# A change to a kernel

A Trainium2 kernel in raw Bass. Each change is traced through the code before it is run; then its result is given, and at the end why.

## The inputs

The reference program's inputs, by name, type and shape:

~~~text
x: float32 [32, 256, 128]
adj: float32 [32, 256, 256]
L0_gnn_w_se: float32 [3, 128]
L0_gnn_b_se: float32 [3]
L0_gnn_conv1_w: float32 [128, 128, 1]
L0_gnn_bn1_g: float32 [128]
L0_gnn_bn1_b: float32 [128]
L0_gnn_bn1_m: float32 [128]
L0_gnn_bn1_v: float32 [128]
L0_gnn_conv2_w: float32 [128, 128, 17]
L0_gnn_bn2_g: float32 [128]
L0_gnn_bn2_b: float32 [128]
L0_gnn_bn2_m: float32 [128]
L0_gnn_bn2_v: float32 [128]
L0_gnn_w_msg: float32 [128, 128]
L0_gnn_b_msg: float32 [128]
L0_gnn_w_ih: float32 [384, 256]
L0_gnn_b_ih: float32 [384]
L0_gnn_w_hh: float32 [384, 128]
L0_gnn_b_hh: float32 [384]
L0_ffn_gate_w: float32 [128, 16]
L0_ffn_gate_b: float32 [16]
L0_ffn_w1: float32 [16, 128, 256]
L0_ffn_w2: float32 [16, 128, 256]
L0_ffn_w3: float32 [16, 256, 128]
L1_gnn_W_t: float32 [128, 128]
L1_gnn_b_t: float32 [128]
L1_gnn_W_h: float32 [128, 128]
L1_gnn_theta: float32 [128, 128]
L1_ffn_gate_w: float32 [128, 8]
L1_ffn_gate_b: float32 [8]
L1_ffn_w1: float32 [8, 128, 512]
L1_ffn_b1: float32 [8, 512]
L1_ffn_w2: float32 [8, 512, 128]
L1_ffn_b2: float32 [8, 128]
L2_gnn_W_rel: float32 [128, 128]
L2_gnn_b_rel: float32 [128]
L2_gnn_W_root: float32 [128, 128]
L2_gnn_ln_gamma: float32 [128]
L2_gnn_ln_beta: float32 [128]
L2_ffn_W_fx: float32 [512, 128]
L2_ffn_b_fx: float32 [512]
L2_ffn_W_x: float32 [512, 128]
L2_ffn_b_x: float32 [512]
L2_ffn_W_slice: float32 [64, 64]
L2_ffn_b_slice: float32 [64]
L2_ffn_temperature: float32 [1, 8, 1, 1]
L2_ffn_hy_in_w: float32 [1168, 512]
L2_ffn_hy_conv_w: float32 [640, 3]
L2_ffn_hy_conv_b: float32 [640]
L2_ffn_hy_dt_bias: float32 [8]
L2_ffn_hy_A_log: float32 [8]
L2_ffn_hy_D: float32 [8]
L2_ffn_hy_fcD_w: float32 [8, 512]
L2_ffn_hy_norm_w: float32 [512]
L2_ffn_hy_out_w: float32 [512, 512]
L2_ffn_out_w: float32 [128, 512]
L2_ffn_out_b: float32 [128]
L3_gnn_Wq: float32 [128, 128]
L3_gnn_Wk: float32 [128, 128]
L3_gnn_Wv: float32 [128, 128]
L3_gnn_Wo: float32 [128, 128]
L3_gnn_bo: float32 [128]
L3_ffn_ln1_w: float32 [128]
L3_ffn_ln2_w: float32 [128]
L3_ffn_wq: float32 [128, 128]
L3_ffn_wk: float32 [64, 128]
L3_ffn_wv: float32 [64, 128]
L3_ffn_wo: float32 [128, 128]
L3_ffn_router_w: float32 [8, 128]
L3_ffn_w1: float32 [8, 341, 128]
L3_ffn_w2: float32 [8, 128, 341]
L3_ffn_w3: float32 [8, 341, 128]
~~~

## The kernel

This version passes the check below. Parts that the changes do not touch are left out, as marked.

~~~python
from contextlib import ExitStack
import numpy as np
import concourse.bass as bass
from concourse import mybir
F32 = mybir.dt.float32
F32R = mybir.dt.float32r
BF16 = mybir.dt.bfloat16
I32 = mybir.dt.int32
U32 = mybir.dt.uint32
ALU = mybir.AluOpType
ACT = mybir.ActivationFunctionType
AX = mybir.AxisListType
# ... lines 13 to 19 left out
TURNS = GRAPHS * NODES // TURN
# ... lines 21 to 85 left out
    for _ in range(4):
# ... lines 87 to 122 left out
def phase_gnn0(nc, c):
# ... lines 124 to 133 left out
    by_parity = "p (n two) -> p two n"
    with ExitStack() as ctx:
        def sb(name, shape):
            return ctx.enter_context(nc.sbuf_tensor("g0_" + name, shape, F32))
# ... lines 138 to 141 left out
        def sbr(name, shape):
            return ctx.enter_context(nc.sbuf_tensor("g0_" + name, shape, F32R))
# ... lines 144 to 164 left out
        hT_ps, hT_ready = sem("hT_ps"), sem("hT_ready")
# ... lines 166 to 182 left out
        route = Route(nc, c, "ffn0", c.moe, ctx, B[2], B[2], B[2])
        with nc.Block() as block:
# ... lines 185 to 215 left out
            def _(v):
# ... lines 217 to 264 left out
                def turn(t, par, first, last):
# ... lines 266 to 300 left out
                    if not first:
                        route.vector_shift(v, t - 1, 1 - par, before)
# ... lines 303 to 306 left out
                    halves = hT[par][:].rearrange(by_parity, two=2)
# ... lines 308 to 315 left out
                    v.scalar_tensor_tensor(q[:], B[1][:], scale2, beside[:].rearrange("p two n -> p (two n)"), ALU.mult, ALU.add).then_inc(xpre_ready, 1)
# ... lines 317 to 332 left out
                route.vector_shift(v, TURNS - 1, 1, TURNS)
# ... lines 334 to 339 left out
            def _(a):
                def evac_hT(t, par):
                    a.wait_ge(hT_ps, t + 1)
                    a.activation(hT[par][:], B[0][:], ACT.Copy).then_inc(hT_ready, 1)
# ... lines 344 to 348 left out
                def turn(t, par, first, last):
# ... lines 350 to 353 left out
                    rows = B[1][:].rearrange("p (g n two) -> p two g n", g=2, two=2)
                    for two in range(2):
                        ins = a.activation(c1[:, two, :, SIDE:SIDE + HALF], rows[:, two, :, :], ACT.Relu, bias=shift1, scale=scale1)
# ... lines 357 to 386 left out
                    a.activation(xconv[:].rearrange(by_parity, two=2), q[:].rearrange("p (two n) -> p two n", two=2), ACT.Relu, bias=shift2).then_inc(xconv_ready, 1)
# ... lines 388 to 399 left out
            def _(pe):
# ... lines 401 to 412 left out
                def turn(t, par, first, last):
                    hTp = hT[par]
                    pe.wait_ge(hT_ready, t + 1)
# ... lines 416 to 500 left out
MOE = {
    "ffn0": Experts(16, 256, 2, True),
    "ffn1": Experts(8, 512, 1, False, capacity=int(np.ceil(1.25 * TILES * P / 8))),
    "ffn3": Experts(8, 341, 2, True, eps=1e-9),
# ... lines 505 to 515 left out
LAYOUT["ffn3"] = Layout(ln2=(P, 1), **moe_fields(MOE["ffn3"]))
def phase_moe(nc, c, name):
    m, L = MOE[name], LAYOUT[name]
    w = {n: L.view(c.block[name], n) for n in L.at}
    r = c.moe
# ... lines 521 to 523 left out
def moe_state(nc, c, name, m, r, ctx):
    def sb(n, shape, dt=F32):
        return ctx.enter_context(nc.sbuf_tensor(f"{name}_{n}", shape, dt))
# ... lines 527 to 534 left out
class Route:
    def __init__(self, nc, c, name, r, ctx, rows_bank, logits_bank, rank_bank, in_phase=True, depth=2):
# ... lines 537 to 539 left out
        self.src = c.X1 if name == "ffn3" else c.X
# ... lines 541 to 543 left out
        def sb(n, shape, dt=F32):
            return ctx.enter_context(nc.sbuf_tensor(f"{name}_r_{n}", shape, dt))
# ... lines 546 to 559 left out
        (self.zeroed, self.filled, self.upto_ready, self.merged, self.squared, self.joined, self.rms, self.var_ready,
         self.rstd_ready, self.shift_ready, self.h_ready, self.hT_ps, self.hT_ready, self.logits_ps,
         self.logits_in, self.top_ready, self.shifted, self.first_eq, self.first_ready, self.hot_first, self.left_ready,
         self.second_top, self.second_eq, self.second_weighed, self.second_ready, self.hot_second, self.chosen_ready, self.exp_ready,
         self.den_ready, self.pair_sum, self.pair_eps, self.pair_inv, self.rank_ps, self.counted, self.used_ready,
         self.picked, self.slots_ready, self.inside_ready, self.kept_ready, self.routed) = (sem(n) for n in (
             "zeroed filled upto_ready merged squared joined rms var_ready "
             "rstd_ready shift_ready h_ready hT_ps hT_ready logits_ps "
             "logits_in top_ready shifted first_eq first_ready hot_first left_ready "
             "second_top second_eq second_weighed second_ready hot_second chosen_ready exp_ready "
             "den_ready pair_sum pair_eps pair_inv rank_ps counted used_ready "
             "picked slots_ready inside_ready kept_ready routed").split())
# ... lines 572 to 609 left out
    def vector_shift(self, v, t, par, now):
        m, w = self.m, self.w
        wait_past(v, self.scattered[par], 16 // self.depth * TT * m.top * (t - par))
        v.tensor_scalar(self.h[par][:, :, D], w["token"][:, ds(t * TT, TT)], 0.0, None, ALU.add)
        v.wait_ge(self.rstd_ready, now)
        v.scalar_tensor_tensor(self.shift[:], self.mean[:], -1.0, self.rstd[:], ALU.mult, ALU.mult).then_inc(self.shift_ready, 1)
    def vector_first(self, v, t, par, now):
        w = self.w
        v.wait_ge(self.logits_ps, now)
        if "gate_b" in w:
            v.tensor_tensor(self.left[:], self.of_tiles(self.logits_bank), self.experts_(w["gate_b"]), ALU.add).then_inc(self.logits_in, 1)
        else:
            v.tensor_scalar(self.left[:], self.of_tiles(self.logits_bank), 1.0, None, ALU.mult).then_inc(self.logits_in, 1)
        v.wait_ge(self.logits_in, now)
# ... lines 624 to 629 left out
        first = self.h[par][:, :, D + 1]
# ... lines 631 to 677 left out
    def vector_places(self, v, t, par, now):
# ... lines 679 to 683 left out
        v.tensor_tensor(self.places[:], places, self.hot[:], ALU.mult).then_inc(self.picked, 1)
        v.wait_ge(self.picked, now)
# ... lines 686 to 718 left out
        for par in range(self.depth):
            g.wait_ge(self.scattered[par], 16 * TT * self.m.top * (TURNS // self.depth))
    def scalar_rows(self, a, t, par, waited=False):
# ... lines 722 to 730 left out
    def scalar_hT(self, a, t):
        a.wait_ge(self.hT_ps, t + 1)
        wait_past(a, self.logits_ps, t)
        if "ln2" in self.w:
            a.activation(self.hT[:], self.rows_bank[:], ACT.Copy, scale=self.w["ln2"]).then_inc(self.hT_ready, 1)
        else:
            a.activation(self.hT[:], self.rows_bank[:], ACT.Copy).then_inc(self.hT_ready, 1)
    def scalar_exp(self, a, t):
        m = self.m
        if m.eps or m.top == 1:
            a.wait_ge(self.shifted, t + 1)
            ins = a.activation(self.probs[:], self.logits[:], ACT.Exp)
        if m.top > 1:
            a.wait_ge(self.second_top, t + 1)
            wait_past(a, self.routed, t)
            ins = a.activation(self.second[:], self.key[:], ACT.Exp)
        ins.then_inc(self.exp_ready, 1)
    def tensor_hT(self, pe, t, par):
        pe.wait_ge(self.h_ready, t + 1)
        wait_past(pe, self.hT_ready, t)
        if self.rows_bank is self.rank_bank:
            wait_past(pe, self.picked, t)
        elif self.rows_bank is self.logits_bank:
            wait_past(pe, self.logits_in, t)
# ... lines 755 to 757 left out
    def tensor_logits(self, pe, t):
        E = self.m.count
        pe.wait_ge(self.hT_ready, t + 1)
        wait_past(pe, self.picked if self.logits_bank is self.rank_bank else self.logits_in, t)
# ... lines 762 to 764 left out
    def tensor_rank(self, pe, t):
# ... lines 766 to 769 left out
        wait_past(pe, self.picked, t)
# ... lines 771 to 776 left out
def moe_table(nc, c, name, m, w, r):
    E, B = m.count, c.bank
    with ExitStack() as ctx:
        def sb(n, shape, dt=F32):
            return ctx.enter_context(nc.sbuf_tensor(f"{name}_t_{n}", shape, dt))
# ... lines 782 to 787 left out
        expert, number, first, limit, past, local = (sb(n, [P, 2]) for n in "expert number first limit past local".split())
# ... lines 789 to 859 left out
def moe_experts(nc, c, name, m, w, r):
    E, NCH, B = m.count, m.chunks, c.bank
    Q = 4
    QUADS = m.tiles // Q
# ... lines 864 to 868 left out
    with ExitStack() as ctx:
        def sb(n, shape, dt=F32):
            return ctx.enter_context(nc.sbuf_tensor(f"{name}_e_{n}", shape, dt))
# ... lines 872 to 903 left out
        with nc.Block() as block:
            @block.sync
            def _(sp):
# ... lines 907 to 915 left out
                every_turn(sp, load, QUADS)
            @block.gpsimd
            def _(g):
# ... lines 919 to 925 left out
                every_turn(g, scatter, QUADS)
                for par in range(2):
                    g.wait_ge(scattered[par], 16 * Q * (QUADS // 2))
            @block.vector
            def _(v):
# ... lines 931 to 980 left out
                every_turn(v, quad, QUADS)
                results(QUADS - 1, 1)
            @block.scalar
            def _(a):
# ... lines 985 to 1023 left out
                every_turn(a, quad, QUADS)
            @block.tensor
            def _(pe):
# ... lines 1027 to 1070 left out
                every_turn(pe, quad, QUADS)
                for k in range(LAG):
                    second_product(*unit_before(QUADS, 0, k, LAG))
def moe_combine(nc, c, name, m, w, r):
    ends = name == c.order[-1]
    with ExitStack() as ctx:
        def sb(n, shape, dt=F32):
            return ctx.enter_context(nc.sbuf_tensor(f"{name}_c_{n}", shape, dt))
# ... lines 1079 to 1140 left out
def phase_gnn1(nc, c):
# ... lines 1142 to 1146 left out
    with ExitStack() as ctx:
        def sb(n, shape, dt=F32):
            return ctx.enter_context(nc.sbuf_tensor(f"g1_{n}", shape, dt))
# ... lines 1150 to 1162 left out
        h_ready, hT_ps, hT_ready = sem("h_ready"), sem("hT_ps"), sem("hT_ready")
# ... lines 1164 to 1166 left out
        route = Route(nc, c, "ffn1", c.moe, ctx, B[4], B[4], B[6], depth=4)
        def routed(t):
            return not isinstance(t, int) or t >= 2
        with nc.Block() as block:
# ... lines 1171 to 1188 left out
            def _(v):
# ... lines 1190 to 1202 left out
                def turn(t, four, last):
# ... lines 1204 to 1208 left out
                    if not first:
                        route.vector_shift(v, t - 1, (four + 3) % 4, counted(v, t))
# ... lines 1211 to 1234 left out
                route.vector_shift(v, TURNS - 1, 3, TURNS)
# ... lines 1236 to 1241 left out
            def _(a):
# ... lines 1243 to 1248 left out
                def evac_hT(t, par):
                    a.wait_ge(hT_ps, t + 1)
                    a.activation(hT[par][:], B[0][:], ACT.Copy).then_inc(hT_ready, 1)
# ... lines 1252 to 1294 left out
            def _(pe):
                mm = pe.matmul
                def to_features(t):
                    pe.wait_ge(h_ready, t + 1)
                    wait_past(pe, hT_ready, t)
# ... lines 1300 to 1302 left out
                def front(t, par):
                    pe.wait_ge(hT_ready, t + 1)
# ... lines 1305 to 1340 left out
def phase_gnn2(nc, c):
# ... lines 1342 to 1347 left out
    with ExitStack() as ctx:
        def sb(n, shape, dt=F32):
            return ctx.enter_context(nc.sbuf_tensor(f"g2_{n}", shape, dt))
        def sem(n):
            return c.sem(f"g2_{n}")
        both = [sb(f"both{i}", [P, TT, D]) for i in range(2)]
# ... lines 1354 to 1361 left out
        hT_ps, hT_ready, agg_ps, agg_ready = sem("hT_ps"), sem("hT_ready"), sem("agg_ps"), sem("agg_ready")
        conv_ps, biased, x_sum = sem("conv_ps"), sem("biased"), sem("x_sum")
        with nc.Block() as block:
# ... lines 1365 to 1402 left out
            def _(a):
# ... lines 1404 to 1418 left out
                def turn(t, par, first, last):
                    a.wait_ge(hT_ps, t + 1)
                    a.activation(hT[par][:], B[4 * par][:], ACT.Copy).then_inc(hT_ready, 1)
# ... lines 1422 to 1428 left out
            def _(pe):
                mm = pe.matmul
                def front(t, par):
                    pe.wait_ge(h_ready, t + 1)
                    wait_past(pe, hT_ready, t - 1)
# ... lines 1434 to 1443 left out
                def conv(t, par):
                    wait_past(pe, x_sum, t - 1)
                    pe.wait_ge(hT_ready, t + 1)
# ... lines 1447 to 1467 left out
def phase_ffn2(nc, c):
# ... lines 1469 to 1486 left out
    with ExitStack() as ctx:
        def sb(n, shape, dt=F32):
            return ctx.enter_context(nc.sbuf_tensor(f"f2_{n}", shape, dt))
# ... lines 1490 to 1518 left out
        (setup, filled, differ_ready, wx_ready, fused_ps, fused, a_exp, h_ready, hT_ps, hT_ready, ph_ps, ph_ready, lg_ps,
# ... lines 1520 to 1523 left out
         otT_ready, pm_ps, pm_ready, swT_ps, swT_ready, fin_ps, biased, x_sum) = (sem(n) for n in (
             "setup filled differ_ready wx_ready fused_ps fused a_exp h_ready hT_ps hT_ready ph_ps ph_ready lg_ps "
# ... lines 1526 to 1530 left out
        with nc.Block() as block:
# ... lines 1532 to 1707 left out
            def _(a):
                a.activation(neg_a[:], w["a_log"], ACT.Exp).then_inc(a_exp, 1)
                def evac_hT(t):
                    a.wait_ge(hT_ps, t + 1)
                    a.activation(hT[:], B[0][:], ACT.Copy).then_inc(hT_ready, 1)
# ... lines 1713 to 1789 left out
            def _(pe):
# ... lines 1791 to 1797 left out
                def lg_piece(t, k):
                    if k == 0:
                        pe.wait_ge(hT_ready, t + 1)
                    wait_past(pe, sw_ready, t * TT + k - 1)
                    mm(LG[k % 2][:], hT[:, k * P:(k + 1) * P], logit_w[:], start=True, stop=True).then_inc(lg_ps, 1)
                def swT_piece(t, par, k, pm_turns=None):
                    if k == 0:
                        pe.wait_ge(hT_ready, t + 2 if pm_turns is None else t + 1)
# ... lines 1806 to 1823 left out
                def tail_p(t, more):
                    pe.wait_ge(otT_ready, t + 1)
                    for g in range(2):
                        if g == 1:
                            pe.wait_ge(hT_ready, t + 3 if more else TURNS)
# ... lines 1829 to 1944 left out
def phase_gnn3(nc, c):
# ... lines 1946 to 1949 left out
    NH, VW, QUADS = 8, 32, 4
    MISC, T_BANK, PV, S = (B[0][:], (B[1][:], B[6][:]), B[7][:], [B[i][:] for i in range(2, 6)])
    with ExitStack() as ctx:
        def sb(n, shape, dt=F32):
            return ctx.enter_context(nc.sbuf_tensor(f"{name}_{n}", shape, dt))
# ... lines 1955 to 1967 left out
        (fill, h_ready, bo_added, hT_ps, hT_ready, q_ps, q_ready, k_ps, k_ready, v_ps, v_ready, sc_ps, low_ready, exp_ready,
         pt_ps, pt_ready, pv_ps, oe_ready, oT_ps, rsum_ready, on_ready, onT_ps, onT_ready, fin_ps, x_sum) = (sem(n) for n in (
             "fill h_ready bo_added hT_ps hT_ready q_ps q_ready k_ps k_ready v_ps v_ready sc_ps low_ready exp_ready "
             "pt_ps pt_ready pv_ps oe_ready oT_ps rsum_ready on_ready onT_ps onT_ready fin_ps x_sum").split())
        def quad_before(t, par, q, first, do):
            if q > 0:
                do(t, par, q - 1)
            elif not first:
                do(t - 1, 1 - par, QUADS - 1)
        with nc.Block() as block:
            @block.sync
            def _(sp):
                def load(t, par, first, last):
                    if not first:
                        wait_past(sp, pt_ready, (t - 1) * 4 * QUADS)
# ... lines 1983 to 1994 left out
            def _(v):
# ... lines 1996 to 2000 left out
                def scores_low(t, q):
                    n = t * QUADS + q
                    v.wait_ge(sc_ps, n + 1)
                    for j in range(4):
                        v.tensor_reduce(low[q % 2][:, j, :], S[j].rearrange("p (q k) -> p q k", q=2), AX.X, ALU.min).then_inc(low_ready, 1)
                def evac_T(t, par, q, units):
                    n = t * QUADS + q
                    g = q // 2
                    if q == 0 and units[0] == 0:
                        v.wait_ge(adj_ready[par], 8 * (t - par) + 16)
                    if units[0] == 0:
                        wait_past(v, pv_ps, n - 1)
                    for j in units:
                        v.wait_ge(pt_ps, 4 * n + j + 1)
                        v.scalar_tensor_tensor(probT[q % 2][:, j, :, :], adj[par][:, 2 * g:2 * g + 2, :], 1e-6,
                                               T_BANK[j % 2].rearrange("p (k q) -> p k q", k=2), ALU.add, ALU.mult).then_inc(pt_ready, 1)
                def evac_hT(t):
                    v.wait_ge(hT_ps, t + 1)
                    wait_past(v, v_ps, t)
                    v.tensor_copy(hT[:], MISC).then_inc(hT_ready, 1)
                def norm_o(t, parity):
                    v.wait_ge(oT_ps, 2 * t + parity + 1)
                    part = MISC.rearrange("p (k i d) -> p k i d", k=TT, d=32)
                    v.reciprocal(rsum[:, parity, :, :], part[:, :, :, HD_G]).then_inc(rsum_ready, 1)
                    v.wait_ge(rsum_ready, 2 * t + parity + 1)
                    v.tensor_tensor(on[:].rearrange("p k (i d) -> p k i d", d=HD_G)[:, :, parity::2, :],
                                    part[:, :, :, 0:HD_G],
                                    rsum[:, parity, :, :, None].broadcast_to([P, TT, 4, HD_G]), ALU.mult).then_inc(on_ready, 1)
                def new_rows(t):
                    v.wait_ge(fin_ps, t + 1)
                    v.wait_ge(bo_added, t + 1)
                    rows_ = ds(t * TT, TT)
                    then(v, v.tensor_tensor(c.X[:, rows_, :], tiles4(MISC), c.X[:, rows_, :], ALU.add), x_sum, t + 1)
                    for k in range(TT):
                        at = ds(t * TT + k, 1)
                        v.bn_stats(c.ST[:, at, :], c.X[:, at, :])
                def tail(t, q):
                    if q in (1, 2):
                        norm_o(t, q - 1)
                    if q == 3:
                        new_rows(t)
                evac_hT(0)
                def turn(t, par, first, last):
                    for q in range(QUADS):
                        scores_low(t, q)
                        quad_before(t, par, q, first, lambda *at: evac_T(*at, (0, 1)))
# ... lines 2047 to 2050 left out
                        quad_before(t, par, q, first, lambda *at: evac_T(*at, (2, 3)))
                every_turn(v, turn)
                evac_T(TURNS - 1, 1, QUADS - 1, (0, 1, 2, 3))
                for q in range(QUADS):
                    tail(TURNS - 1, q)
            @block.scalar
            def _(a):
# ... lines 2058 to 2062 left out
                def evac_k(t, par):
                    a.wait_ge(k_ps, t + 1)
                    a.activation(kT[par][:], MISC, ACT.Copy).then_inc(k_ready, 1)
# ... lines 2066 to 2069 left out
                def exp(t, q):
                    n = t * QUADS + q
                    wait_past(a, pt_ps, 4 * (n - 1))
                    for j in range(4):
                        a.wait_ge(low_ready, 4 * n + j + 1)
                        for qt in range(2):
                            ins = a.activation(prob[q % 2][:, j, qt, :], S[j][:, qt * NODES:qt * NODES + NODES], ACT.Exp,
                                               bias=low[q % 2][:, j, qt:qt + 1], scale=-1.0)
                        ins.then_inc(exp_ready, 1)
                def evac_o(t, par, q):
                    n = t * QUADS + q
                    g, parity = q // 2, q % 2
                    a.wait_ge(pv_ps, n + 1)
                    if g == 0:
                        wait_past(a, oT_ps, 2 * t - 1 + parity)
                    a.activation(oe[parity][:, g * NODES:(g + 1) * NODES], PV[:, 0:NODES], ACT.Copy).then_inc(oe_ready, 1)
                def evac_onT(t):
                    a.wait_ge(onT_ps, t + 1)
                    a.activation(onT[:], MISC, ACT.Copy).then_inc(onT_ready, 1)
# ... lines 2089 to 2102 left out
                def turn(t, par, first, last):
                    for q in range(QUADS):
                        exp(t, q)
                        if q >= 2:
                            evac_o(t, par, q - 2)
                        elif not first:
                            evac_o(t - 1, 1 - par, q + 2)
# ... lines 2110 to 2116 left out
                        if q == 2 and not first:
                            evac_onT(t - 1)
# ... lines 2119 to 2121 left out
                evac_o(TURNS - 1, 1, 2)
                evac_o(TURNS - 1, 1, 3)
                evac_onT(TURNS - 1)
            @block.tensor
            def _(pe):
# ... lines 2127 to 2133 left out
                def q_proj(t):
                    pe.wait_ge(hT_ready, t + 1)
# ... lines 2136 to 2140 left out
                def v_proj(t):
                    pe.wait_ge(k_ready, t + 1)
# ... lines 2143 to 2146 left out
                def scores(t, par, q):
                    n = t * QUADS + q
                    g, parity = q // 2, q % 2
                    if q == 0:
                        pe.wait_ge(q_ready, t + 1)
                        pe.wait_ge(k_ready, t + 1)
# ... lines 2153 to 2160 left out
                def turn_T(t, par, q, units):
                    n = t * QUADS + q
# ... lines 2163 to 2170 left out
                def product_v(t, par, q):
                    n = t * QUADS + q
                    g, parity = q // 2, q % 2
                    pe.wait_ge(pt_ready, 4 * n + 4)
                    if q == 0:
                        pe.wait_ge(v_ready, t + 1)
                    wait_past(pe, oe_ready, n)
                    for kt in range(2):
                        for j in range(4):
                            ins = mm(PV[32 * j:32 * j + 32, 0:NODES], vv[par][:, 2 * g + kt, 2 * j + parity, :],
                                     probT[q % 2][:, j, kt, :], start=(kt == 0), stop=(kt == 1), skip_group_check=True)
                    ins.then_inc(pv_ps, 1)
                def outputs_T(t, parity, end=0):
                    pe.wait_ge(oe_ready, t * QUADS + 3 + parity)
                    if parity == 0 and end == 2:
                        pe.wait_ge(x_sum, t)
                    elif parity == 0 and end == 1:
# ... lines 2188 to 2190 left out
                    elif end:
                        pe.wait_ge(on_ready, 2 * t + 1)
                    else:
                        pe.wait_ge(k_ready, t + 3)
# ... lines 2195 to 2197 left out
                def tokens_T(t):
                    pe.wait_ge(on_ready, 2 * t + 2)
                    for k in range(TT):
                        ins = pe.transpose(MISC[:, k * P:(k + 1) * P], on[:, k, :], c.ident[:])
                    ins.then_inc(onT_ps, 1)
                def final(t):
                    pe.wait_ge(onT_ready, t + 1)
                    for k in range(TT):
                        ins = mm(MISC[:, k * P:(k + 1) * P], onT[:, k * P:(k + 1) * P], w["wo"], start=True, stop=True)
                    ins.then_inc(fin_ps, 1)
# ... lines 2208 to 2212 left out
                def turn(t, par, first, last):
                    for q in range(QUADS):
# ... lines 2215 to 2217 left out
                        if not first:
                            if q in (1, 2):
                                outputs_T(t - 1, q - 1, 1 if last else 0)
                            if q == 3:
                                final(t - 1)
                        quad_before(t, par, q, first, lambda *at: turn_T(*at, (0, 1)))
                        if q >= 2:
                            product_v(t, par, q - 2)
                        elif not first:
                            product_v(t - 1, 1 - par, q + 2)
# ... lines 2228 to 2235 left out
                        if q == 2 and not first:
                            tokens_T(t - 1)
                every_turn(pe, turn)
                turn_T(TURNS - 1, 1, QUADS - 1, (0, 1, 2, 3))
                product_v(TURNS - 1, 1, 2)
                product_v(TURNS - 1, 1, 3)
                outputs_T(TURNS - 1, 0, 2)
                outputs_T(TURNS - 1, 1, 2)
                tokens_T(TURNS - 1)
                final(TURNS - 1)
def phase_att3(nc, c):
    name = "att3"
    L, W = LAYOUT[name], c.block[name]
    w = {n: L.view(W, n) for n in L.at}
    NH, QUADS = 4, 2
    M0, M1, T_BANK, PV = c.bank[0][:], c.bank[1][:], c.bank[6][:], c.bank[7][:]
    S = [c.bank[i][:] for i in range(2, 6)]
# ... lines 2253 to 2259 stand in the diff
        def sem(n):
            return c.sem(f"{name}_{n}")
        h, hT = sb("h", [P, TT, D]), sb("hT", [P, TURN])
        qT = [sb(f"qT{i}", [P, TURN]) for i in range(2)]
        kT = [sb(f"kT{i}", [P, TURN]) for i in range(2)]
        vv = [sb(f"v{i}", [P, TT, NH, HD_A]) for i in range(2)]
        low = [sb(f"low{i}", [P, 4, 2]) for i in range(2)]
        prob = [sb(f"prob{i}", [P, 4, WIDTH]) for i in range(2)]
        probT = [sb(f"probT{i}", [P, 4, WIDTH]) for i in range(2)]
        sums, rsum = [sb(f"sums{i}", [P, TT, NH]) for i in range(2)], sb("rsum", [P, TT, NH])
        oe, on, onT, t1 = sb("oe", [P, TURN]), sb("on", [P, TT, D]), sb("onT", [P, TURN]), sb("t1", [P, TURN])
        mean_sq, rs2, scale2, shift2 = (sb(n, [P, TILES]) for n in ("mean_sq", "rs2", "scale2", "shift2"))
        far16, ident16 = sb("far16", [P, P], BF16), sb("ident16", [P, P], BF16)
        (once, square_ready, rs2_ready, rows_scaled, h_ready, hT_ps, hT_ready, q_ps, q_ready, k_ps, k_ready, v_ps, v_ready,
         rope, sc_ps, low_ready, exp_ready, pt_ps, pt_ready, pv_ps, oe_ready, oT_ps, rsum_ready, on_ready, onT_ps, onT_ready,
         fin_ps, x1_ready, x_sum) = (sem(n) for n in (
# ... lines 2276 to 2282 stand in the diff
            elif not first:
                do(t - 1, 1 - par, QUADS - 1)
        def since(t, turns):
            return not (isinstance(t, int) and t < turns)
        with nc.Block() as block:
            @block.gpsimd
            def _(g):
                route.pool_begin(g)
                g.wait_ge(square_ready, 1)
                g.tensor_tensor(rs2[:], mean_sq[:], c.minus_half[:], ALU.pow).then_inc(rs2_ready, 1)
                def turn(t, par, first, last):
                    if since(t, 2):
                        route.pool_rstd(g, t - 2)
                    if since(t, 3):
# ... lines 2297 to 2304 left out
            def _(v):
# ... lines 2306 to 2319 left out
                def rope_into(t, n, ps, scale, out):
                    v.wait_ge(ps, t + 1)
                    def two(ap):
                        return ap.rearrange("p (g n) -> p g n", g=2)
                    wide = [w[x][:, None, :].broadcast_to([P, 2, NODES]) for x in ("cos", "sin")]
                    v.scalar_tensor_tensor(two(t1[:]), two(M0), scale, wide[0], ALU.mult, ALU.mult)
                    then(v, v.scalar_tensor_tensor(two(M1), two(M1), scale, wide[1], ALU.mult, ALU.mult), rope, n + 1)
                    return v.tensor_tensor(out, M1, t1[:], ALU.add)
                def rope_q(t, par):
                    rope_into(t, t * 2, q_ps, -HD_A ** -0.5, qT[par][:]).then_inc(q_ready, 1)
                def rope_k(t, par):
                    rope_into(t, t * 2 + 1, k_ps, 1.0, kT[par][:]).then_inc(k_ready, 1)
                def scores_low(t, q):
                    n = t * QUADS + q
                    v.wait_ge(sc_ps, n + 1)
                    for j in range(4):
                        for qt, (c0, keys) in enumerate(SPAN):
                            ins = v.tensor_reduce(low[q][:, j, qt:qt + 1], S[j][:, c0:c0 + keys], AX.X, ALU.min)
                        ins.then_inc(low_ready, 1)
                def evac_T(t, par, q, j):
                    n = t * QUADS + q
                    if (1 - q, j) in ACT_T:
                        return
                    v.wait_ge(pt_ps, 4 * n + j + 1)
                    wait_past(v, pv_ps, n - 1)
                    v.tensor_copy(probT[q][:, j, :], T_BANK[:, 0:WIDTH]).then_inc(pt_ready, 1)
                def norm_o(t, par):
                    v.wait_ge(oT_ps, t + 1)
                    v.reciprocal(rsum[:], sums[par][:]).then_inc(rsum_ready, 1)
                    v.wait_ge(rsum_ready, t + 1)
                    v.tensor_tensor(on[:].rearrange("p k (i d) -> p k i d", d=HD_A), M1.rearrange("p (k i d) -> p k i d", k=TT, d=HD_A),
                                    rsum[:, :, :, None].broadcast_to([P, TT, NH, HD_A]), ALU.mult).then_inc(on_ready, 1)
                def new_rows(t):
                    v.wait_ge(fin_ps, t + 1)
                    v.wait_ge(x1_ready, t + 1)
                    rows_ = ds(t * TT, TT)
                    then(v, v.tensor_tensor(c.X1[:, rows_, :], tiles4(M0), c.X1[:, rows_, :], ALU.add), x_sum, t + 1)
                    v.tensor_tensor(c.X[:, rows_, :], c.X[:, rows_, :], c.X1[:, rows_, :], ALU.add)
                    for k in range(TT):
                        at = ds(t * TT + k, 1)
                        ins = v.bn_stats(c.ST[:, at, :], c.X1[:, at, :])
                    ins.then_inc(route.rows_in, 1)
                rope_q(0, 0)
                rope_k(0, 0)
                def turn(t, par, first, last):
# ... lines 2365 to 2402 stand in the diff
                norm_o(TURNS - 1, 1)
                new_rows(TURNS - 1)
                route.vector_second(v, TURNS - 3, TURNS - 2)
                route.vector_chosen(v, TURNS - 3, TURNS - 2)
                route.vector_places(v, TURNS - 3, 1, TURNS - 2)
                route.vector_gates(v, TURNS - 3, TURNS - 2)
                for t in (TURNS - 2, TURNS - 1):
                    route.vector_stats(v, t, t + 1)
                    route.vector_shift(v, t, t % 2, t + 1)
# ... lines 2412 to 2417 left out
            def _(a):
# ... lines 2419 to 2429 left out
                def evac_hT(t):
                    a.wait_ge(hT_ps, t + 1)
                    wait_past(a, v_ps, t)
                    a.activation(hT[:], M0, ACT.Copy, scale=w["ln1"]).then_inc(hT_ready, 1)
# ... lines 2434 to 2436 left out
                def exp(t, par, q, j):
                    n = t * QUADS + q
                    a.wait_ge(low_ready, 4 * n + j + 1)
                    wait_past(a, pt_ps, 4 * (n - 2) + j + 1)
                    for qt, (c0, keys) in enumerate(SPAN):
                        ins = a.activation(prob[q][:, j, c0:c0 + keys], S[j][:, c0:c0 + keys], ACT.Exp,
                                           bias=low[q][:, j, qt:qt + 1], scale=-1.0,
                                           accum_out=sums[par][:, 2 * q + qt, j:j + 1])
                    ins.then_inc(exp_ready, 1)
                def evac_T(t, par, q, j):
                    n = t * QUADS + q
                    a.wait_ge(pt_ps, 4 * n + j + 1)
                    wait_past(a, pv_ps, n - 1)
                    a.activation(probT[q][:, j, :], T_BANK[:, 0:WIDTH], ACT.Copy).then_inc(pt_ready, 1)
                def evac_o(t, q):
                    a.wait_ge(pv_ps, t * QUADS + q + 1)
                    if q == 0:
                        wait_past(a, oT_ps, t)
                    a.activation(oe[:, q * NODES:(q + 1) * NODES], PV[:, 0:NODES], ACT.Copy).then_inc(oe_ready, 1)
                def evac_onT(t):
                    a.wait_ge(onT_ps, t + 1)
                    a.activation(onT[:], M0, ACT.Copy).then_inc(onT_ready, 1)
                a.wait_ge(rows_scaled, 1)
                rows_h(0)
                evac_hT(0)
                evac_v(0, 0)
                rows_h(1)
                rows_x1(0)
                def turn(t, par, first, last):
# ... lines 2466 to 2504 stand in the diff
                route.scalar_exp(a, TURNS - 3)
                for t in (TURNS - 2, TURNS - 1):
                    route.scalar_rows(a, t, t % 2)
                    route.scalar_hT(a, t)
                    route.scalar_exp(a, t)
            @block.tensor
            def _(pe):
                mm = pe.matmul
                def to_features(t):
                    pe.wait_ge(h_ready, t + 1)
                    wait_past(pe, v_ready, t)
                    wait_past(pe, x_sum, t - 2)
                    for k in range(TT):
                        ins = pe.transpose(M0[:, k * P:(k + 1) * P], h[:, k, :], c.ident[:])
                    ins.then_inc(hT_ps, 1)
                def q_proj(t):
# ... lines 2521 to 2527 stand in the diff
                def k_proj(t):
                    pe.wait_ge(q_ready, t + 1)
                    mm(M0, w["wk"], hT[:], start=True, stop=True)
                    mm(M1, w["wk_rot"], hT[:], start=True, stop=True).then_inc(k_ps, 1)
                def v_proj(t):
                    pe.wait_ge(k_ready, t + 1)
                    for k in range(TT):
                        ins = mm(M0[:, k * P:(k + 1) * P], hT[:, k * P:(k + 1) * P], w["wv"], start=True, stop=True)
                    ins.then_inc(v_ps, 1)
                def scores(t, par, q):
                    n = t * QUADS + q
                    if q == 0:
                        pe.wait_ge(q_ready, t + 1)
                        pe.wait_ge(k_ready, t + 1)
# ... lines 2542 to 2552 left out
                def turn_T(t, par, q, j):
                    n = t * QUADS + q
                    pe.wait_ge(exp_ready, 4 * n + j + 1)
                    wait_past(pe, pt_ready, 4 * n + j)
                    for qt, kt, col in BLOCKS:
                        src = SPAN[qt][0] + kt * P
                        ins = pe.transpose(T_BANK[:, col:col + P], prob[q][:, j, src:src + P], c.ident[:])
                    ins.then_inc(pt_ps, 1)
                def product_v(t, par, q):
                    n = t * QUADS + q
                    pe.wait_ge(pt_ready, 4 * n + 4)
                    if q == 0:
                        pe.wait_ge(v_ready, t + 1)
                    wait_past(pe, oe_ready, n)
                    for kt in range(2):
                        for j in range(4):
                            cols, src = (slice(0, NODES), probT[q][:, j, 0:NODES]) if kt == 0 else (slice(P, NODES), probT[q][:, j, NODES:WIDTH])
                            ins = mm(PV[32 * j:32 * j + 32, cols], vv[par][:, 2 * q + kt, j, :], src,
                                     start=(kt == 0), stop=(kt == 1), skip_group_check=True)
                    ins.then_inc(pv_ps, 1)
# ... lines 2573 to 2583 stand in the diff
                def tokens_T(t, end=False):
                    pe.wait_ge(on_ready, t + 1)
                    if end:
                        pe.wait_ge(x_sum, t)
                    else:
                        pe.wait_ge(v_ready, t + 3)
                    for k in range(TT):
                        ins = pe.transpose(M0[:, k * P:(k + 1) * P], on[:, k, :], c.ident[:])
                    ins.then_inc(onT_ps, 1)
                def final(t):
                    pe.wait_ge(onT_ready, t + 1)
                    for k in range(TT):
                        ins = mm(M0[:, k * P:(k + 1) * P], onT[:, k * P:(k + 1) * P], w["wo"], start=True, stop=True)
                    ins.then_inc(fin_ps, 1)
                to_features(0)
                q_proj(0)
                k_proj(0)
                v_proj(0)
                pe.wait_ge(once, 1)
# ... lines 2603 to 2645 stand in the diff
                product_v(TURNS - 1, 1, 0)
                product_v(TURNS - 1, 1, 1)
                outputs_T(TURNS - 1, True)
                tokens_T(TURNS - 1, True)
                final(TURNS - 1)
                route.tensor_rank(pe, TURNS - 3)
                for t in (TURNS - 2, TURNS - 1):
                    route.tensor_hT(pe, t, t % 2)
                    route.tensor_logits(pe, t)
                    route.tensor_rank(pe, t)
PHASES = {"gnn0": phase_gnn0, "gnn1": phase_gnn1, "gnn2": phase_gnn2,
          "ffn2": phase_ffn2,
          "gnn3": phase_gnn3, "att3": phase_att3}
PHASES.update({n: (lambda nc, c, n=n: phase_moe(nc, c, n)) for n in MOE})
def program(nc, dram, order):
    with ExitStack() as ctx:
        c = Core()
        c.order, c.dram = order, dram
        c.adjT, c.adj = (dram[n].rearrange("(t k p) n -> t p k n", p=P, k=4) for n in ("adjT", "adj"))
        def sb(name, shape, dt=F32):
            return ctx.enter_context(nc.sbuf_tensor(name, shape, dt))
        c.sem = lambda name: ctx.enter_context(nc.semaphore(name))
# ... lines 2668 to 2683 left out
        c.bank = [ctx.enter_context(nc.psum_tensor(f"bank{i}", [P, 512], F32)) for i in range(8)]
# ... lines 2685 to 2716 left out
        for k, name in enumerate(order):
            if name == "att3":
                c.X1 = sb("X1", [P, TILES, D])
            c.src = c.X1 if name == "ffn3" else c.X
            nxt = order[k + 1] if k + 1 < len(order) else None
            if nxt in MOE:
                c.moe, c.moe_memory = Core(), ExitStack()
                moe_state(nc, c, nxt, MOE[nxt], c.moe, c.moe_memory)
# ... lines 2725 to 2750 left out
def layout_arrays(inp):
# ... lines 2752 to 2756 left out
    out["gnn0"] = dict(
        conv1=a["conv1_w"][:, :, 0].T, conv2=a["conv2_w"].transpose(1, 2, 0), w_se=a["w_se"].T, b_se=a["b_se"],
        bn=np.stack([a[f"bn{l}_{k}"] for l in (1, 2) for k in "gbmv"], 1), w_msg=a["w_msg"].T, b_msg=rows(a["b_msg"]),
        w_ih=a["w_ih"].reshape(3, D, 2, D).transpose(3, 2, 0, 1), w_hh=a["w_hh"].reshape(3, D, D).transpose(2, 0, 1),
        b_ih=a["b_ih"].reshape(3, D).T, b_hh=a["b_hh"].reshape(3, D).T)
    for name, prefix in (("ffn0", "L0_ffn_"), ("ffn1", "L1_ffn_")):
        a, m = of(prefix), MOE[name]
        first = np.concatenate([a["w1"], a["w2"]], 2) if m.gated else a["w1"]
# ... lines 2765 to 2774 left out
    for k in range(2):
        diagonal[k * SL:(k + 1) * SL, k * SL:(k + 1) * SL] = a["W_slice"].T
# ... lines 2777 to 2781 left out
    out["ffn2"] = dict(
        w_fx=a["W_fx"].T, b_fx=rows(a["b_fx"]), w_x=chunks(a["W_x"]), b_x=a["b_x"].reshape(KC, P).T, w_slice=diagonal,
        b_slice=rows(np.tile(a["b_slice"], HEADS2)), temp=rows(a["temperature"]), in_w=chunks(a["hy_in_w"].T),
        conv_x=chunks(conv[:IN2]), convb_x=cb[:IN2].reshape(KC, P).T,
        conv_bc=conv[IN2:].reshape(2, NS2, TAPS2).transpose(1, 0, 2), convb_bc=cb[IN2:].reshape(2, NS2).T,
        dt_bias=rows(np.tile(a["hy_dt_bias"], 2)), a_log=rows(np.tile(a["hy_A_log"], 2)), skip=rows(a["hy_D"]),
        fcd=chunks(a["hy_fcD_w"].T), norm_w=rows(a["hy_norm_w"]), hy_out=chunks(a["hy_out_w"].T),
        out_w=chunks(a["out_w"].T), out_b=rows(a["out_b"]),
# ... lines 2790 to 2793 left out
    out["gnn3"] = dict(wq=a["Wq"].T, wk=a["Wk"].T, wv=a["Wv"].T, qmask=head * np.float32(-HD_G ** -0.5), wo=a["Wo"].T,
# ... lines 2795 to 2803 left out
    out["att3"] = dict(
        ln1=a["ln1_w"], wq=a["wq"].T, wq_rot=a["wq"].T[:, turned], wk=a["wk"].T[:, kv], wk_rot=a["wk"].T[:, kv[turned]],
        wv=a["wv"].T[:, kv], cos=np.cos(angle), sin=np.sin(angle) * np.where(d < HD_A // 2, -1, 1)[:, None],
        far=far, wo=a["wo"].T)
    m = MOE["ffn3"]
    second = np.zeros((m.count, 3 * P, D), np.float32)
    second[:, 0:m.hidden] = a["w2"].transpose(0, 2, 1)
    first = np.zeros((D, m.count, 2, m.padded), np.float32)
    for k, part in enumerate((a["w1"], a["w3"])):
        first[:, :, k, 0:m.hidden] = part.transpose(2, 0, 1)
    out["ffn3"] = dict(ln2=a["ln2_w"], gate_w=a["router_w"].T, w1=first,
                       w3=second.reshape(m.count, m.chunks, P, D).transpose(2, 0, 1, 3), **moe_numbers(m))
    return {n: LAYOUT[n].pack(out[n]) for n in out}
ORDER = ["gnn0", "ffn0", "gnn1", "ffn1", "gnn2", "ffn2", "gnn3", "att3", "ffn3"]
# ... lines 2818 to 2831 left out
~~~

## The check

Each version is built for the chip and then run in the instruction-level simulator with its race detector on. The run must end, and the outputs must be finite and agree with the reference within bounds. A version can fail by a data race, a semaphore race, a deadlock, NaN or inf, wrong values, a read of memory that it has not written, or a refusal by the build. The simulator fills memory that was never written with NaN and refuses most reads of bytes that still belong to an earlier tile.

## Change 1, to the kernel above

~~~diff
--- before.py
+++ after.py
@@ -2253,7 +2253,7 @@
     SPAN = [(0, 128), (128, 256)]
     BLOCKS = [(0, 0, 0), (1, 0, 128), (1, 1, 256)]
     WIDTH = 384
-    ACT_T = ((0, 1), (0, 3))
+    ACT_T = ((0, 2), (1, 2))
     with ExitStack() as ctx:
         def sb(n, shape, dt=F32):
             return ctx.enter_context(nc.sbuf_tensor(f"{name}_{n}", shape, dt))
@@ -2276,7 +2276,7 @@
              "once square_ready rs2_ready rows_scaled h_ready hT_ps hT_ready q_ps q_ready k_ps k_ready v_ps v_ready "
              "rope sc_ps low_ready exp_ready pt_ps pt_ready pv_ps oe_ready oT_ps rsum_ready on_ready onT_ps onT_ready "
              "fin_ps x1_ready x_sum").split())
-        route = Route(nc, c, "ffn3", c.moe, ctx, M1, M1, M1)
+        route = Route(nc, c, "ffn3", c.moe, ctx, M1, PV[:, 320:384], PV[:, 256:320])
         def quad_before(t, par, q, first, do):
             if q > 0:
                 do(t, par, q - 1)
@@ -2365,38 +2365,35 @@
                     two, three = counted(v, t - 1), counted(v, t - 2)
                     def T(q, j):
                         quad_before(t, par, q, first, lambda *at: evac_T(*at, j))
-                    scores_low(t, 0)
                     T(0, 0)
                     if since(t, 2):
                         route.vector_stats(v, t - 2, two)
+                    scores_low(t, 0)
+                    T(0, 1)
+                    if since(t, 2):
+                        route.vector_shift(v, t - 2, par, two)
+                    if not last:
+                        rope_q(t + 1, 1 - par)
+                    T(0, 3)
                     if since(t, 3):
                         route.vector_second(v, t - 3, three)
-                    T(0, 1)
                     if not last:
-                        rope_q(t + 1, 1 - par)
-                    T(0, 2)
+                        rope_k(t + 1, 1 - par)
+                    T(1, 0)
                     if since(t, 3):
                         route.vector_chosen(v, t - 3, three)
-                    if since(t, 2):
-                        route.vector_shift(v, t - 2, par, two)
-                    T(0, 3)
-                    if not last:
-                        rope_k(t + 1, 1 - par)
                     scores_low(t, 1)
-                    T(1, 0)
+                    T(1, 1)
+                    if not first:
+                        norm_o(t - 1, 1 - par)
                     if since(t, 3):
                         route.vector_places(v, t - 3, 1 - par, three)
-                    T(1, 1)
-                    if not first:
-                        norm_o(t - 1, 1 - par)
-                    T(1, 2)
-                    if since(t, 3):
                         route.vector_gates(v, t - 3, three)
                     T(1, 3)
+                    if not first:
+                        new_rows(t - 1)
                     if since(t, 2):
                         route.vector_first(v, t - 2, par, two)
-                    if not first:
-                        new_rows(t - 1)
                 every_turn(v, turn, begin=3)
                 for j in range(4):
                     evac_T(TURNS - 1, 1, 1, j)
@@ -2466,39 +2463,38 @@
                     def T(q, j):
                         if (q, j) in ACT_T:
                             quad_before(t, par, q, first, lambda *at: evac_T(*at, j))
-                    if not first:
-                        evac_o(t - 1, 0)
-                    exp(t, par, 0, 0)
                     if not last:
                         evac_hT(t + 1)
-                    T(0, 1)
+                    exp(t, par, 0, 0)
                     exp(t, par, 0, 1)
                     exp(t, par, 0, 2)
-                    T(0, 3)
+                    T(0, 2)
                     exp(t, par, 0, 3)
-                    if since(t, 3):
-                        route.scalar_exp(a, t - 3)
+                    if not first:
+                        evac_o(t - 1, 0)
                     if since(t, 2):
                         route.scalar_rows(a, t - 2, par)
                     if not (isinstance(t, int) and t >= TURNS - 2):
                         rows_h(t + 2)
+                    if since(t, 3):
+                        route.scalar_exp(a, t - 3)
                     if not first:
                         evac_o(t - 1, 1)
-                    exp(t, par, 1, 0)
                     if not last:
                         evac_v(t + 1, 1 - par)
+                    exp(t, par, 1, 0)
                     exp(t, par, 1, 1)
+                    T(1, 2)
                     exp(t, par, 1, 2)
+                    if not first:
+                        evac_onT(t - 1)
                     if since(t, 2):
                         route.scalar_hT(a, t - 2)
                     exp(t, par, 1, 3)
-                    if not first:
-                        evac_onT(t - 1)
                     if not last:
                         rows_x1(t + 1)
                 every_turn(a, turn, begin=3)
-                for _, j in ACT_T:
-                    evac_T(TURNS - 1, 1, 1, j)
+                evac_T(TURNS - 1, 1, 1, 2)
                 evac_o(TURNS - 1, 0)
                 evac_o(TURNS - 1, 1)
                 evac_onT(TURNS - 1)
@@ -2521,7 +2517,7 @@
                     pe.wait_ge(hT_ready, t + 1)
                     wait_past(pe, k_ready, t)
                     if since(t, 4):
-                        pe.wait_ge(route.logits_in, t - 3)
+                        pe.wait_ge(route.hT_ready, t - 3)
                     wait_past(pe, on_ready, t - 2)
                     mm(M0, w["wq"], hT[:], start=True, stop=True)
                     mm(M1, w["wq_rot"], hT[:], start=True, stop=True).then_inc(q_ps, 1)
@@ -2573,11 +2569,9 @@
                 def outputs_T(t, end=False):
                     pe.wait_ge(oe_ready, (t + 1) * QUADS)
                     if end:
-                        pe.wait_ge(route.logits_in, t - 1)
+                        pe.wait_ge(route.hT_ready, t - 1)
                     else:
                         pe.wait_ge(k_ready, t + 3)
-                    if since(t, 2):
-                        pe.wait_ge(route.picked, t - 1 if not end else TURNS - 3)
                     for k in range(TT):
                         ins = pe.transpose(M1[:, k * P:(k + 1) * P], oe[:, k * P:(k + 1) * P], c.ident[:])
                     ins.then_inc(oT_ps, 1)
@@ -2603,43 +2597,41 @@
                 def turn(t, par, first, last):
                     def T(q, j):
                         quad_before(t, par, q, first, lambda *at: turn_T(*at, j))
+                    T(0, 0)
                     scores(t, par, 0)
-                    if not first:
-                        product_v(t - 1, 1 - par, 0)
                     if not last:
                         to_features(t + 1)
-                    T(0, 0)
                     T(0, 1)
                     if not last:
                         q_proj(t + 1)
                     T(0, 2)
+                    if not first:
+                        product_v(t - 1, 1 - par, 0)
                     T(0, 3)
                     if not last:
                         k_proj(t + 1)
                     scores(t, par, 1)
+                    T(1, 0)
                     if not first:
                         product_v(t - 1, 1 - par, 1)
                     if not last:
                         v_proj(t + 1)
-                    T(1, 0)
+                    T(1, 1)
                     if since(t, 3):
-                        if not last:
-                            pe.wait_ge(k_ready, t + 2)
                         route.tensor_rank(pe, t - 3)
                     if not first:
                         outputs_T(t - 1, last)
-                    T(1, 1)
                     T(1, 2)
+                    if not first:
+                        tokens_T(t - 1, last)
                     if since(t, 2):
                         pe.wait_ge(on_ready, t)
                         route.tensor_hT(pe, t - 2, par)
-                    if not first:
-                        tokens_T(t - 1, last)
                     T(1, 3)
+                    if not first:
+                        final(t - 1)
                     if since(t, 2):
                         route.tensor_logits(pe, t - 2)
-                    if not first:
-                        final(t - 1)
                 every_turn(pe, turn, begin=3)
                 for j in range(4):
                     turn_T(TURNS - 1, 1, 1, j)
~~~

### Trace

1. The diff, in order.
- `ACT_T` changes from ((0, 1), (0, 3)) to ((0, 2), (1, 2)). It decides which of ACT and DVE evacuates `T_BANK` (bank 6).
- `Route(...)`: rows stay in `M1` (bank 1). Logits move to `PV[:, 320:384]` and rank to `PV[:, 256:320]`, both in bank 7.
- DVE turn: `scores_low`, the T calls, rope, the route pieces, `norm_o` and `new_rows` are reordered.
- ACT turn: `evac_hT` comes first, `evac_o` comes after the first exps, `scalar_exp` follows `scalar_rows`, and `T(1, 2)` is new. The epilogue evacuates j=2.
- `q_proj` and the end case of `outputs_T` wait on `route.hT_ready` instead of `logits_in`. The `picked` wait is dropped.
- PE turn: reordered, and the `k_ready` wait before `tensor_rank` is dropped.

2. Are all transposes evacuated exactly once? `T(0, j)` maps to unit (t-1, 1, j) and `T(1, j)` to (t, 0, j). DVE skips when `(1 - q, j) in ACT_T`, so it skips j=2 in both halves, and its printed calls are j = 0, 1, 3 twice. ACT calls `T(0, 2)` and `T(1, 2)`. In the epilogue DVE loops over j and skips 2, and ACT runs `evac_T(TURNS - 1, 1, 1, 2)`. Each turn gives 8 increments of `pt_ready`. PE's `wait_past(pe, pt_ready, 4 * n + j)` serializes the two incrementing engines, so the count has one meaning.

3. Can the three engines block each other? Take turn t=5.
- PE: `T(0,0)` needs exp(4,1,0), finished in turn 4. scores(5,0) and to_features(6) then release ACT's `evac_hT(6)`. DVE does T(0,0), stats and scores_low, so exp(5,0,0) proceeds.
- PE T(0,1) needs DVE T(0,0). q_proj(6) needs `hT_ready` 7 and route.hT_ready 3, which is scalar_hT(2), issued by ACT in turn 4. T(0,2) needs DVE T(0,1). ACT T(0,2) frees PE T(0,3), which frees DVE T(0,3).
- DVE `vector_second(2)` precedes `vector_chosen(2)`, and ACT's scalar_exp(2) waits `second_top`. scalar_rows(3) before it needs vector_shift(3), which is earlier on DVE.
- PE T(1,0), product_v(4,1), v_proj(6), T(1,1), tensor_rank(2), outputs_T(4). DVE T(1,0), T(1,1), norm_o(4). ACT evac_o(4,1) releases outputs_T. ACT T(1,2) comes after exp(5,1,1), whose scores_low(5,1) is before DVE T(1,1).
- PE tokens_T(4) needs norm_o(4). `evac_onT` then `scalar_hT` match PE's tokens, hT order. final(4) releases new_rows(4), and logits(3) releases vector_first(3).
No cycle appears in printed lines.

4. First and last trips. q_proj(3), issued in turn 2, precedes tensor_hT(0), so `since(t, 4)` starts at the right value: q_proj(4) waits for 1. In the last turn outputs_T(TURNS-2, end) waits for hT_ready TURNS-3, which is scalar_hT(TURNS-4), the last rows put in `M1`. The final call waits for TURNS-2, which is scalar_hT(TURNS-3). Both values are reachable and cover the read of the rows.

5. Does any write of `M1` overtake a reader? tensor_hT(t-2) follows `pe.wait_ge(on_ready, t)`, so norm_o(t-1) has read. outputs_T waits `k_ready` t+2, so rope_k(t+1) has read. q_proj(t+1) waits on_ready t-1 and route.hT_ready t-2. Logits and rank no longer live in bank 1, so the dropped `picked` and `k_ready` waits have nothing left to guard there.

6. Bytes in bank 7. product_v writes columns 0 to 255, rank 256 to 319, logits 320 to 383: disjoint. The exact widths used by Route are in left-out lines. With 8 experts and `TT` tiles a turn, the 64-column slices are plausible. `tensor_logits` now takes the `logits_in` branch, since the two slices are different objects, and `tensor_rank` still has `wait_past(pe, self.picked, t)`. Each region's own bytes are guarded.

7. Does a start flag spoil a sum? The PSUM page of the Trainium skill says the first matmul of a group clears bits over the whole bank and quadrant, not data. product_v finishes kt=0 and kt=1 for all j before PE issues rank or logits, and matmuls are in program order. No printed group is left open across another in the same bank and quadrant.

8. Bank 7 as a bank. The same page says that TensorE writing and ScalarE or VectorE reading one bank and quadrant at once collide even at disjoint columns. It asks for guarding by bank × quadrant. So which waits order the new users?
- vector_first(t-3) against product_v(t-1, 0): PE passes T(0,1), which needs DVE's T(0,0), issued after vector_first on an in-order engine. Ordered.
- vector_places(t-3) against evac_o(t-1,1): norm_o(t-1) precedes it on DVE and needs outputs_T, which waits `oe_ready` 2t. Ordered.
- tensor_rank(t-3) against evac_o(t-1,1): product_v(t-1,1) increments pv_ps to 2t, and ACT then reads `PV[:, 0:NODES]`. PE goes on to v_proj(t+1), which waits k_ready from DVE; then T(1,1), which waits exp(t,0,1), before evac_o on ACT, and pt_ready 8t+1 from DVE. Then comes rank. Its printed wait is picked. Some of its waits are left out. The `oe_ready` wait is in outputs_T, after tensor_rank. Nothing printed orders this pair.

9. Numbers for t=5: ACT's evac_o(4,1) starts at pv_ps 10 and gives oe_ready 10. PE's last wait on oe_ready before tensor_rank(2) is product_v(4,1)'s `wait_past(pe, oe_ready, n)` with n=9. The tenth is not awaited until outputs_T(4). PE may thus write columns 256 up of bank 7 while ACT reads columns 0 to 255 in the same quadrants.

10. A second pair: vector_places(t-3) reads rank after norm_o on DVE. PE's tensor_logits(t-2) follows `on_ready` t (norm_o, before places), T(1,3), which needs ACT's T(1,2), final, which needs evac_onT, route.hT_ready from ACT, and logits_in t-2 from the previous turn. None is a DVE event after places. This pair, too, is open on bank 7.

11. Weighing. Counts, cycles and bytes close. What remains is rank or logits writes by PE in bank 7 against ACT's evac_o and DVE's places, ordered by no printed wait. The first is met from turn 3 on. If the detector compares only bytes, the version would pass. If it goes by bank, as the check's mention of bank conflicts suggests, a data race is forecast at evac_o against tensor_rank.

Verdict before the run: it fails with a data race (chance of passing: 42 in 100).

### Result

The version failed with a data race.

~~~text
PsumBankConflict: PSUM bank conflict (core 0): PE WRITE(bank7) and the earlier Activation READ(bank7) both use PSUM bank 7, partitions 0-31, and nothing orders them: the earlier instruction is Activation instruction #3234 and engine PE is only synchronized with Activation instructions through #3223.
Prior Instruction I-21733 : ACT Activation wait:S[att3_pv_ps]>=6 out=[dt.float32@att3_oe_set+256:[[512, 128], [1, 256]]] in=[dt.float32@bank7_set:[[512, 128], [1, 256]], 0, 1, 0] func=ActivationFunctionType.Copy  update:S[att3_oe_ready]++1
Current Instruction I-22910 :  PE Matmult wait:S[ffn3_r_counted]>=1 out=[dt.float32@bank7_set+256:[[512, 128], [1, 32]]] in=[dt.bfloat16@ffn3_r_chosen_set:[[32, 128], [1, 32]], dt.bfloat16@ffn3_upto16_set:[[128, 128], [1, 128]]] start_tensor_calc=True stop_tensor_calc=False tile_size=(128, 128) tile_position=(0, 0) 
~~~

## Trying a fix

Steps 8 and 9 found this pair: in the message, ACT's read with `att3_pv_ps` 6 is `evac_o(2, 1)`, and PE's write at column 256 is `tensor_rank(0)`. Rank needs `oe_ready` 6. Step 10's pair, `vector_places` against `tensor_logits`, needs `picked`.

~~~diff
--- before.py
+++ after.py
@@ -2619,4 +2619,5 @@
                     T(1, 1)
                     if since(t, 3):
+                        pe.wait_ge(oe_ready, t * QUADS)
                         route.tensor_rank(pe, t - 3)
                     if not first:
@@ -2632,4 +2633,5 @@
                         final(t - 1)
                     if since(t, 2):
+                        wait_past(pe, route.picked, t - 2)
                         route.tensor_logits(pe, t - 2)
                 every_turn(pe, turn, begin=3)
@@ -2644,4 +2646,5 @@
                 for t in (TURNS - 2, TURNS - 1):
                     route.tensor_hT(pe, t, t % 2)
+                    pe.wait_ge(route.picked, t)
                     route.tensor_logits(pe, t)
                     route.tensor_rank(pe, t)
~~~

At t=3 rank now waits for `oe_ready` 6, which `evac_o(2, 1)` gives without needing that rank; `outputs_T` waits for the same count next. `picked` reaches t - 2 in `vector_places(t - 3)`, whose rank and `norm_o` inputs PE issued earlier, so no cycle is added. The end case waits for counts that the kernel before the change also reached. The remaining risk is another bank 7 or bank 1 pair that rests on left-out lines. Chance of passing: 82 in 100.

The patched version passed the check.

The run confirms that the bank 7 pairs it exercised are now ordered; the patched version was not run on a chip. The patch cures the fault and keeps the new banks and the new turn order. It gives up the overlap of rank with `evac_o(t - 1, 1)`. No run tested the two `picked` waits alone, so the need for each, above all the one after the loop, is not proven.

## Why change 1 failed

The Trainium skill's PSUM page decides: a TensorE write and a ScalarE read of one bank and quadrant need order, even at disjoint columns. Before the change, of the printed PE writes only product_v's used bank 7, and its `wait_past(pe, oe_ready, n)` was enough. By that page an overlap raises `PSUM_COLLISION` and the read mostly returns wrong data, so a chip could be harmed (not run).

The trace in hindsight. The forecast was right. Steps 8 and 9 decided it; the t=5 numbers (pv_ps 10, oe_ready 10, n=9) become 6, 6 and 5 in the reported turn 3.

Step 2 has one false count: "Each turn gives 8 increments of `pt_ready`". Turn 0 gives 4, since `elif not first` skips T(0, j), and the epilogue gives the last 4.

Step 6 rested on left-out widths ("plausible"); the message shows 32 columns for the rank matmul, inside the slice. Step 8 also left some rank waits unseen; the message confirms that they do not order the pair.

Step 11 cites "the check's mention of bank conflicts", but the check as printed mentions none; the support was the PSUM page alone. The result settles step 11's doubt: the checker goes by bank. Step 10's second pair, places against logits, was not reported; the patched version orders it with `wait_past(pe, route.picked, t - 2)` in the loop and `pe.wait_ge(route.picked, t)` after it.

To carry over. When a change moves a matmul output into free columns of a PSUM bank already in use, check each new write, and each new read of the result, against every other engine's access to that bank and quadrant, and find the wait that orders the two, whichever comes first.
